# A change to a kernel

A Trainium2 kernel in Tile. Each change is traced through the code before it is run; then its result is given, and at the end why.

## The inputs

From the reference program:

~~~python
kernel_name = 'mk_conv_preact_d2_conv_nchw64_07db83'
~~~

The reference program's inputs, by name, type and shape:

~~~text
x: float32 [4, 64, 256, 256]
L0_conv_w_in: float32 [510, 64]
L0_conv_w_dw: float32 [170, 1, 3, 3]
L0_conv_fft_weight: float32 [170, 1, 1, 8, 5]
L0_conv_w_out: float32 [64, 170]
L1_conv_ln1_g: float32 [2, 64]
L1_conv_ln1_b: float32 [2, 64]
L1_conv_lam_re: float32 [2, 64]
L1_conv_lam_im: float32 [2, 64]
L1_conv_B_re: float32 [2, 64, 64]
L1_conv_B_im: float32 [2, 64, 64]
L1_conv_C_re: float32 [2, 64, 128]
L1_conv_C_im: float32 [2, 64, 128]
L1_conv_D: float32 [2, 64]
L1_conv_log_step: float32 [2, 64]
L1_conv_ln2_g: float32 [2, 64]
L1_conv_ln2_b: float32 [2, 64]
L1_conv_ff_enc: float32 [2, 64, 64]
L1_conv_ff_dec: float32 [2, 64, 64]
L1_conv_fusion_w: float32 [64, 128]
L1_conv_fusion_b: float32 [64]
~~~

## The kernel

This version passes the check below. Parts that the changes do not touch are left out, as marked.

~~~python
import math
from contextlib import ExitStack
import numpy as np
import concourse.bass as bass
import concourse.tile as tile
from concourse import mybir
from concourse._compat import with_exitstack
F32 = mybir.dt.float32
I32 = mybir.dt.int32
AF = mybir.ActivationFunctionType
ALU = mybir.AluOpType
PSUM = bass.MemoryType.PSUM
DRAM = bass.MemoryType.DRAM
C = 64
HID = 170
S = 256
P = 128
GROUPS = (64, 64, 42)
LN_EPS = 1e-5
GN_EPS = 1e-5
R0 = 8
NS0 = S // R0
R1 = 16
NS1 = S // R1
NCH = S * S // 16
SEG = 512
NSEG = NCH // SEG
def _layout(parts):
    at, n = {}, 0
    for name, width in parts:
        at[name] = (n, width)
        n += width
    return at, n
CONST_AT, CONST_N = _layout(
    [("ident", 128), ("swap", 128), ("nswap", 128), ("cen", 128), ("gm", 128), ("q2t", 128),
     ("qi2", 128), ("selt", 128), ("on2", 2), ("sgn", 1)]
)
W0_AT, W0_N = _layout([("gw", 384), ("ow", 384), ("wfr", 340), ("fwt", 170)])
PRM = ("lre", "lim", "lst", "d", "g1", "b1", "g2", "b2")
W1_AT, W1_N = _layout(
    [("bst", 64), ("bsw", 64), ("cf1", 64), ("cf2", 64), ("cb1", 64), ("cb2", 64),
     ("enc", 128), ("dec", 64), ("ft", 64)] + [(n, 1) for n in PRM] + [("fb", 1)]
)
def _constants():
    out = np.zeros((P, CONST_N), np.float64)
    def put(name, a):
        o, w = CONST_AT[name]
        out[: a.shape[0], o : o + w] = a
    eye = np.eye(P)
    swap = np.roll(eye, C, axis=0)
    put("ident", eye)
    put("swap", swap)
    put("nswap", -swap)
    put("cen", eye - np.kron(np.eye(2), np.full((C, C), 1.0 / C)))
    pair = np.kron(np.eye(C // 2), np.ones((2, 2)))
    put("gm", np.kron(np.ones((2, 2)), pair) / 4.0)
    put("on2", np.kron(np.eye(2), np.full((C, 1), 1.0 / C)))
    put("sgn", np.concatenate([-np.ones((C, 1)), np.ones((C, 1))]))
    r, c = np.meshgrid(np.arange(8), np.arange(8), indexing="ij")
    q, sel = [], []
    for k1 in range(8):
        for k2 in range(5):
            own = k1 in (0, 4) and k2 in (0, 4)
            if k2 in (0, 4) and k1 > 4:
                continue
            w = np.zeros(40)
            w[k1 * 5 + k2] += 0.5
            w[((8 - k1) % 8 if k2 in (0, 4) else k1) * 5 + k2] += 0.5
            ang = 2 * np.pi * (k1 * r + k2 * c) / 8
            q.append(np.cos(ang).ravel() / 8 * (1 if own else math.sqrt(2)))
            sel.append(w)
            if not own:
                q.append(np.sin(ang).ravel() / 8 * math.sqrt(2))
                sel.append(w)
    q, sel = np.array(q), np.array(sel)
    assert q.shape == (64, 64) and np.allclose(q @ q.T, np.eye(64))
    q = q.reshape(64, 8, 8)
    q2t = np.zeros((8, 2, 8, 2, 64))
    for pc in range(2):
        q2t[:, pc, :, pc, :] = q.transpose(1, 2, 0)
    q2t = q2t.reshape(128, 128)
    put("q2t", q2t)
    qi2 = q2t.reshape(4, 2, 16, 128).transpose(3, 1, 0, 2)
    put("qi2", qi2.reshape(128, 128))
    put("selt", np.concatenate([sel, sel]).T)
    return out.astype(np.float32)
@with_exitstack
def tile_kernel(ctx: ExitStack, tc: tile.TileContext, x, cst, w0, winp, wdwp, w1, out):
    nc = tc.nc
    nb = x.shape[0]
    def new(pool, shape, tag, bufs=None, dt=F32):
        return pool.tile(shape, dt, tag=tag, name=tag, **({} if bufs is None else {"bufs": bufs}))
    cpool = ctx.enter_context(tc.tile_pool(name="const", bufs=1))
    dpool = ctx.enter_context(tc.tile_pool(name="scratch", bufs=1, space=DRAM))
    gpool = ctx.enter_context(tc.tile_pool(name="gn", bufs=2))
    ct = new(cpool, [P, CONST_N], "ct")
    nc.sync.dma_start(out=ct, in_=cst)
    def con(name):
        o, w = CONST_AT[name]
        return ct[:, o : o + w]
    ident, swap, nswap = con("ident"), con("swap"), con("nswap")
    mhalf = new(cpool, [P, 32], "mhalf")
    nc.vector.memset(mhalf, -0.5)
    x1d = [new(dpool, [C, S, S], f"x1d{b}") for b in range(nb)]
    moments2 = [new(cpool, [P, 2], f"mv2_{b}") for b in range(nb)]
    def group_norm(mv, psum, tag, keep):
        ps = new(psum, [P, 512], tag)
        nc.tensor.matmul(ps[:, 0:1], lhsT=con("gm"), rhs=mv[:, 0:1], start=True, stop=True)
        nm = new(gpool, [P, 1], f"nm{keep}")
        nc.vector.tensor_scalar(nm, ps[:, 0:1], -1.0, None, ALU.mult)
        dev = new(gpool, [P, 1], "dev")
        nc.vector.tensor_tensor(dev, mv[:, 0:1], nm, ALU.add)
        var = new(gpool, [P, 1], "var")
        nc.vector.scalar_tensor_tensor(var, dev, dev, mv[:, 1:2], ALU.mult, ALU.add)
        ps2 = new(psum, [P, 512], tag)
        nc.tensor.matmul(ps2[:, 0:1], lhsT=con("gm"), rhs=var, start=True, stop=True)
        ve = new(gpool, [P, 1], "ve")
        nc.vector.tensor_scalar(ve, ps2[:, 0:1], GN_EPS, None, ALU.add)
        rs = new(gpool, [P, 1], f"rs{keep}")
        nc.gpsimd.tensor_tensor(rs, ve, mhalf[:, 0:1], ALU.pow)
        return nm, rs
    def normalise(o, i, nm, rs):
        nc.gpsimd.tensor_scalar(o, i, nm, rs, ALU.add, ALU.mult)
    with ExitStack() as l0:
        wp = l0.enter_context(tc.tile_pool(name="w0", bufs=1))
        ld = l0.enter_context(tc.tile_pool(name="ld0", bufs=2))
        wk = l0.enter_context(tc.tile_pool(name="wk0", bufs=2))
        pp = l0.enter_context(tc.tile_pool(name="ps0", bufs=2, space=PSUM))
        w0t = new(wp, [P, W0_N], "w0t")
        nc.sync.dma_start(out=w0t, in_=w0)
        def wt0(name):
            o, w = W0_AT[name]
            return w0t[:, o : o + w]
        gw = wt0("gw").rearrange("p (g m) -> p g m", g=3)
        ow = wt0("ow").rearrange("p (g m) -> p g m", g=3)
        sw = new(wp, [P, 18, P], "sw")
        with tc.tile_pool(name="prep0", bufs=1) as prep:
            dw = new(prep, [P, 18 * P], "dw")
            nc.sync.dma_start(out=sw.rearrange("p a b -> p (a b)"), in_=winp)
            nc.sync.dma_start(out=dw, in_=wdwp)
            nc.vector.tensor_tensor(sw.rearrange("p a b -> p (a b)"), sw.rearrange("p a b -> p (a b)"), dw, ALU.mult)
        wsp = new(wp, [P, 2, HID], "wsp")
        ps = new(pp, [P, 512], "f1", 1)
        nc.tensor.matmul(ps[:, :HID], lhsT=con("selt")[0:40, :], rhs=wt0("fwt")[0:40, :], start=True, stop=True)
        for k in range(2):
            nc.vector.tensor_copy(wsp[:, k, :], ps[:, :HID])
        def stat_chunk(b, s, stats):
            t = new(ld, [P, 4 * S], "sx", 3)
            for h in range(2):
                nc.sync.dma_start(
                    out=t[h * C : (h + 1) * C, :].rearrange("p (r w) -> p r w", r=4),
                    in_=x[b, :, h * 128 + s * 4 : h * 128 + s * 4 + 4, :],
                )
            for h in range(2):
                nc.vector.bn_stats(stats[:, 2 * s + h, :], t[:, h * 512 : (h + 1) * 512])
        out_stats = {}
        def load(b, s, nm, rs):
            if s == 0:
                out_stats[b] = new(wk, [P, 2 * NS0, 6], "stats2")
            r0 = s * R0
            er = new(ld, [P, 4, S], "er")
            pr = new(ld, [P, R0, 128], "pr")
            at = new(ld, [P, 5, S + 2], "at")
            for k in range(2):
                h = slice(k * C, (k + 1) * C)
                nc.sync.dma_start(out=pr[h], in_=x[b, :, r0 : r0 + R0, k * 128 : (k + 1) * 128])
            for k in range(2):
                h = slice(k * C, (k + 1) * C)
                lo = 1 if (s == 0 and k == 0) else 0
                hi = 4 if (s == NS0 - 1 and k == 1) else 5
                f = r0 - 1 + k + 2 * lo
                nc.sync.dma_start(out=at[h, lo:hi, 1 : S + 1], in_=x[b, :, f : f + 2 * (hi - lo) - 1 : 2, :])
                nc.sync.dma_start(out=er[h], in_=x[b, :, r0 + k : r0 + R0 : 2, :])
            pn = new(wk, [P, 8, R0, 16], "pn")
            normalise(pn, pr.rearrange("p r (j c) -> p j r c", c=16), nm, rs)
            nc.gpsimd.memset(at[:, :, 0 : S + 2 : S + 1], 0.0)
            lo, hi = (1 if s == 0 else 0), (4 if s == NS0 - 1 else 5)
            normalise(at[:, lo:hi, 1 : S + 1], at[:, lo:hi, 1 : S + 1], nm, rs)
            if s == 0:
                nc.gpsimd.memset(at[0:C, 0, 1 : S + 1], 0.0)
                normalise(at[C:P, 0, 1 : S + 1], at[C:P, 0, 1 : S + 1], nm[C:P], rs[C:P])
            if s == NS0 - 1:
                nc.gpsimd.memset(at[C:P, 4, 1 : S + 1], 0.0)
                normalise(at[0:C, 4, 1 : S + 1], at[0:C, 4, 1 : S + 1], nm[0:C], rs[0:C])
            en = new(wk, [P, 4, S], "en")
            normalise(en, er, nm, rs)
            hw = new(wk, [P, 8, 2, HID], "hw")
            return {"er": er, "at": at, "pn": pn, "en": en, "hw": hw, "b": b, "s": s, "stats2": out_stats[b]}
        def spec1(t, j):
            ps = new(pp, [P, 512], "f1", 1)
            nc.tensor.matmul(ps[:, : 2 * HID], lhsT=t["pn"][:, j].rearrange("p r c -> p (r c)"), rhs=wt0("wfr"), start=True, stop=True)
            hs = new(wk, [P, 2 * HID], "hs", 3)
            nc.scalar.copy(hs, ps[:, : 2 * HID])
            t["hs", j] = hs
        def spec2(t, j):
            ps = new(pp, [P, 512], "f2", 1)
            nc.tensor.matmul(ps[:, : 2 * HID], lhsT=con("q2t"), rhs=t.pop(("hs", j)), start=True, stop=True)
            nc.vector.tensor_tensor(
                t["hw"][:, j], ps[:, : 2 * HID].rearrange("p (k c) -> p k c", k=2), wsp, ALU.mult
            )
        def spectral(t):
            for j in range(8):
                spec1(t, j)
                if j:
                    spec2(t, j - 1)
                yield
            spec2(t, 7)
            yield
        def conv(t, half, g):
            c0 = half * 128
            ps = new(pp, [P, 4, 128], "sp")
            def tap(side, dx, first=False, last=False):
                nc.tensor.matmul(
                    ps, lhsT=sw[:, (g * 2 + side) * 3 + dx, :],
                    rhs=t["at"][:, side : side + 4, c0 + dx : c0 + dx + 128], start=first, stop=last,
                )
            tap(0, 0, first=True)
            n = GROUPS[g]
            for j in range(8):
                for o in range(2):
                    nc.tensor.matmul(
                        ps[o * C : o * C + n, :, j * 16 : (j + 1) * 16],
                        lhsT=t["hw"][:, j, half, g * C : g * C + n],
                        rhs=con("qi2")[:, o * C : (o + 1) * C].rearrange("p (m c) -> p m c", m=4),
                        start=False, stop=False,
                    )
            for side, dx in ((0, 1), (0, 2), (1, 0), (1, 1)):
                tap(side, dx)
            tap(1, 2, last=True)
            pg = new(pp, [P, 4, 128], "gate")
            nc.tensor.matmul(pg, lhsT=gw[:, g, :], rhs=t["en"][:, :, c0 : c0 + 128], start=True, stop=True)
            ge = new(wk, [P, 4, 128], "ge")
            nc.scalar.activation(ge, pg, AF.Gelu)
            fu = new(wk, [P, 4, 128], "fu")
            nc.vector.tensor_tensor(fu, ps, ge, ALU.mult)
            t["fu", half, g] = fu
        def project(t, half, g):
            if g == 0:
                t["po"] = new(pp, [P, 4, 128], "po")
            po = t["po"]
            nc.tensor.matmul(po, lhsT=ow[:, g, :], rhs=t.pop(("fu", half, g)), start=(g == 0), stop=(g == 2))
            if g < 2:
                return
            if half == 0:
                t["x1"] = new(wk, [P, 4, S], "x1")
            c0 = half * 128
            o = t["x1"][:, :, c0 : c0 + 128]
            nc.vector.tensor_tensor(o, po, t["er"][:, :, c0 : c0 + 128], ALU.add)
            nc.vector.bn_stats(t["stats2"][:, 2 * t["s"] + half, :], o)
            if half == 1:
                if t["s"] == NS0 - 1:
                    moments(moments2[t["b"]], t["stats2"])
                r0 = t["s"] * R0
                for k in range(2):
                    nc.sync.dma_start(
                        out=x1d[t["b"]][:, r0 + k : r0 + R0 : 2, :], in_=t["x1"][k * C : (k + 1) * C]
                    )
        def moments(mv, stats):
            nc.vector.bn_aggr(mv, stats.rearrange("p a b -> p (a b)"))
            return mv
        stats1 = new(wk, [P, 2 * NS0, 6], "stats1")
        for s in range(NS0):
            stat_chunk(0, s, stats1)
        norm = group_norm(moments(new(gpool, [P, 2], "mv"), stats1), pp, "gate", "1")
        cur = load(0, 0, *norm)
        for _ in spectral(cur):
            pass
        lag = None
        nxt_stats = None
        for b in range(nb):
            for s in range(NS0):
                if b + 1 < nb:
                    if s == 0:
                        nxt_stats = new(wk, [P, 2 * NS0, 6], "stats1")
                    stat_chunk(b + 1, s, nxt_stats)
                if s + 1 < NS0:
                    nxt = load(b, s + 1, *norm)
                elif b + 1 < nb:
                    norm = group_norm(moments(new(gpool, [P, 2], "mv"), nxt_stats), pp, "gate", "1")
                    nxt = load(b + 1, 0, *norm)
                else:
                    nxt = None
                steps = spectral(nxt) if nxt is not None else iter(())
                for half in range(2):
                    for g in range(3):
                        conv(cur, half, g)
                        if lag is not None:
                            project(*lag)
                        lag = (cur, half, g)
                        for _ in range(1 if g else 2):
                            next(steps, None)
                for _ in steps:
                    pass
                cur = nxt
        project(*lag)
    NA, NB = (16, 8), (33, 25)
    wda = [new(dpool, [P, NA[d] * P], f"wda{d}") for d in range(2)]
    wdb = [new(dpool, [P, NB[d] * P], f"wdb{d}") for d in range(2)]
    fxd = [new(dpool, [NS1, 2, P, 8 * S], f"fxd{b}") for b in range(nb)]
    prm = [new(cpool, [P, 9], f"prm{d}") for d in range(2)]
    decay = [new(cpool, [P, 1], f"decay{d}") for d in range(2)]
# ... lines 302 to 306 left out
    TS, TT, STT = nc.vector.tensor_scalar, nc.vector.tensor_tensor, nc.vector.scalar_tensor_tensor
    MAGIC = 12582912.0
    def par(d, name):
        k = (PRM + ("fb",)).index(name)
        return prm[d][:, k : k + 1]
    with ExitStack() as l1w:
        sp = l1w.enter_context(tc.tile_pool(name="prep1", bufs=1))
        pp = l1w.enter_context(tc.tile_pool(name="psw", bufs=4, space=PSUM))
        n_tmp = [0]
        def tmp(n=1, dt=F32):
            n_tmp[0] += 1
            return new(sp, [P, n], f"tmp{n_tmp[0]}", None, dt)
        def exp(v):
            a, n, r, p = tmp(), tmp(), tmp(), tmp()
# ... lines 321 to 337 left out
        def sincos(v):
# ... lines 339 to 342 left out
            rest = 2 * math.pi - 6.28125
            mid = float(np.float32(round(rest * 2**21) / 2**21))
            STT(r, n, -mid, r, ALU.mult, ALU.add)
            STT(r, n, -(rest - mid), r, ALU.mult, ALU.add)
# ... lines 347 to 353 left out
        def cmul(o_r, o_i, a_r, a_i, b_r, b_i):
            n = a_r.shape[-1]
            u, v = new(sp, [P, 256], "cm_u"), new(sp, [P, 256], "cm_v")
            TS(u[:, :n], a_i, b_i, None, ALU.mult)
            TS(v[:, :n], a_i, b_r, None, ALU.mult)
            STT(o_r, a_r, b_r, u[:, :n], ALU.mult, ALU.subtract)
            STT(o_i, a_r, b_i, v[:, :n], ALU.mult, ALU.add)
        def mul(a, b):
            o = tmp()
            TT(o, a, b, ALU.mult)
            return o
# ... lines 365 to 367 left out
        for d in range(2):
            wt = new(sp, [P, W1_N], "w1t")
            nc.sync.dma_start(out=wt, in_=w1[d])
            def w(name):
                o, n = W1_AT[name]
                return wt[:, o : o + n]
# ... lines 374 to 383 left out
            TT(step[d], mag, mag, ALU.mult)
            pr, pi = new(sp, [P, 17], "pr"), new(sp, [P, 17], "pi")
            nc.vector.memset(pr[:, 0:1], 1.0)
            nc.vector.memset(pi[:, 0:1], 0.0)
            nc.vector.tensor_copy(pr[:, 1:2], lbr)
            nc.vector.tensor_copy(pi[:, 1:2], lbi)
            for n in (1, 2, 4, 8):
                o = slice(n + 1, 2 * n + 1)
                cmul(pr[:, o], pi[:, o], pr[:, 1 : n + 1], pi[:, 1 : n + 1], pr[:, n : n + 1], pi[:, n : n + 1])
            nr, den, di = tmp(), mul(lre, lre), tmp()
            TS(nr, lbr, -1.0, None, ALU.add)
# ... lines 395 to 400 left out
            qr, qi = mul(qr, di), mul(qi, di)
            wr, wi = new(sp, [P, 17], "wr"), new(sp, [P, 17], "wi")
            cmul(wr, wi, pr, pi, qr, qi)
            def cols(tag):
                return new(sp, [P, 8], tag + "r"), new(sp, [P, 8], tag + "i")
            er, ei = new(sp, [P, 9], "pher"), new(sp, [P, 9], "phei")
            nc.vector.memset(er[:, 0:1], 1.0)
            nc.vector.memset(ei[:, 0:1], 0.0)
            cmul(er[:, 1:2], ei[:, 1:2], cs, sn, cs, sn)
            for n in (1, 2, 4):
                o = slice(n + 1, 2 * n + 1)
                cmul(er[:, o], ei[:, o], er[:, 1 : n + 1], ei[:, 1 : n + 1], er[:, n : n + 1], ei[:, n : n + 1])
            (e1r, e1i), (e2r, e2i), (ar, ai), (br, bi) = cols("ea"), cols("eb"), cols("ca"), cols("cb")
            cmul(e1r, e1i, er[:, 0:8], ei[:, 0:8], lbr, lbi)
            cmul(e2r, e2i, e1r, e1i, lbr, lbi)
            eneg = new(sp, [P, 8], "eneg")
            TS(eneg, ei[:, 1:9], -1.0, None, ALU.mult)
            cmul(ar, ai, er[:, 1:9], eneg, qr, qi)
            cmul(br, bi, ar, ai, lbr, lbi)
            (sr, si_), (dr, di_) = cols("su"), cols("di")
            for o, w_, op in ((sr, wr, ALU.add), (si_, wi, ALU.add), (dr, wr, ALU.subtract), (di_, wi, ALU.subtract)):
                TT(o, w_[:, 15:7:-1], w_[:, 0:8], op)
                TS(o, o, 0.5, None, ALU.mult)
# ... lines 424 to 433 left out
            ur, ui = r, i
            turns = new(sp, [P, 2, SEG], "turns")
            co, si = turns[:, 0], turns[:, 1]
            nc.vector.memset(co[:, 0:1], 1.0)
            nc.vector.memset(si[:, 0:1], 0.0)
            n = 1
            while n < SEG:
# ... lines 441 to 444 left out
                n *= 2
            TS(si, si, con("sgn"), None, ALU.mult)
            nc.sync.dma_start(out=turnd[d], in_=turns)
            su = tmp()
            TT(su, ui, con("sgn"), ALU.mult)
            TS(rot[d], ident, ur, None, ALU.mult)
            STT(rot[d], nswap, su, rot[d], ALU.mult, ALU.add)
            bsw = new(sp, [P, C], "bsw")
            TS(bsw, w("bsw"), con("sgn"), None, ALU.mult)
            u = new(sp, [P, C], "gu")
            def gmat(o, r, i):
                TS(u, w("bst"), r, None, ALU.mult)
                STT(o, bsw, i, u, ALU.mult, ALU.add)
            gx, gl = new(sp, [P, 7, C], "gx"), new(sp, [P, 7, C], "gl")
            gs, gd = new(sp, [P, 8, C], "gs"), new(sp, [P, 8, C], "gd")
            gb = new(sp, [P, 2, C], "gb")
            for j in range(7):
                gmat(gx[:, j], ar[:, j : j + 1], ai[:, j : j + 1])
# ... lines 463 to 466 left out
            for j in range(2):
                gmat(gb[:, j], wr[:, j : j + 1], wi[:, j : j + 1])
            wta = new(sp, [P, 16, P], "wta")
            wtb = new(sp, [P, 33, P], "wtb")
            def turned(o, *halves):
                ps = new(pp, [P, 512], "pw")
                for h, m in enumerate(halves):
                    nc.tensor.matmul(ps[h * C : (h + 1) * C, :P], lhsT=m, rhs=ident, start=True, stop=True)
                nc.vector.tensor_copy(o, ps[:, :P])
            for k, g in enumerate((gs, gd)):
                if d == 1:
                    for r in range(4):
                        turned(wta[:, k * 4 + r], g[:, 2 * r], g[:, 2 * r + 1])
                else:
                    for q in range(8):
                        turned(wta[:, k * 8 + q], g[:, q], g[:, q])
            nc.sync.dma_start(out=wda[d], in_=wta[:, : NA[d]].rearrange("p a b -> p (a b)"))
            for j in range(7):
                if d == 1:
                    turned(wtb[:, j], *((gl[:, j], gx[:, j]) if j < 4 else (gx[:, j], gl[:, j])))
                else:
                    turned(wtb[:, j], gl[:, j], gl[:, j])
                    turned(wtb[:, 7 + j], gx[:, j], gx[:, j])
            at_w = 7 if d == 1 else 14
            at_e = 9 if d == 1 else 17
            e0 = new(sp, [P, 2, C], "e0")
            c1, c2 = new(sp, [P, C], "c1"), new(sp, [P, C], "c2")
            for f, (n1, n2) in enumerate((("cf1", "cf2"), ("cb1", "cb2"))):
                TS(c1, w(n1), con("sgn"), -2.0, ALU.mult, ALU.mult)
                TS(c2, w(n2), -2.0, None, ALU.mult)
                def emat(o, r, i):
                    TS(u, c1, r, None, ALU.mult)
                    STT(o, c2, i, u, ALU.mult, ALU.add)
                emat(e0[:, f, :], pr[:, 0:1], pi[:, 0:1])
                for j in range(8):
                    for p, (r, i) in enumerate(((e1r, e1i), (e2r, e2i))):
                        h = 1 - p if (d == 1 and j >= 4) else p
                        emat(wtb[:, at_e + 8 * f + j, h * C : (h + 1) * C], r[:, j : j + 1], i[:, j : j + 1])
            dd = new(sp, [P, P], "dd")
            TS(dd, ident, par(d, "d"), None, ALU.mult)
            def inner(ps, hi, ho, kind):
                terms = ((0, 0), (0, 1)) if kind == 0 else ((1, kind - 1),)
                for n, (j, f) in enumerate(terms):
                    nc.tensor.matmul(
                        ps[hi * C : (hi + 1) * C, ho * C : (ho + 1) * C], lhsT=gb[:, j], rhs=e0[:, f, :],
                        start=(n == 0), stop=(n == len(terms) - 1),
                    )
# ... lines 514 to 550 left out
    stp = ctx.enter_context(tc.tile_pool(name="states", bufs=1))
# ... lines 552 to 556 left out
    def rows_of(s):
        for k in range(2):
            for hi in range(2):
                yield slice(k * C, (k + 1) * C), slice(4 * hi, 4 * hi + 4), s * R1 + 8 * hi + (k ^ hi)
    def along_columns(t, off, s):
        return t[:, off : off + NCH].rearrange("p (g q s) -> p s q g", g=16, q=16)[:, s]
    def along_rows(t, off, s, hi):
        o = off + s * S + hi * 128
        v = t[:, o : o + 128].rearrange("p (r k g) -> p k r g", r=4, k=2)
        return v[:, ::-1] if hi else v
    def variance(psv, i, sq):
        for k in range(4):
            nc.tensor.matmul(
                psv[:, (i * 4 + k) * 2 : (i * 4 + k) * 2 + 2], lhsT=sq[:, k * P : (k + 1) * P],
                rhs=con("on2"), start=True, stop=True,
            )
    def rstd(wk, psv):
        ve, r = new(wk, [P, 32], "ve"), new(wk, [P, 32], "rs")
        nc.vector.tensor_scalar(ve, psv[:, :32], LN_EPS, None, ALU.add)
        nc.gpsimd.tensor_tensor(r, ve, mhalf, ALU.pow)
        w = new(wk, [P, 32, C], "rw", 1)
        nc.vector.tensor_copy(w, r.unsqueeze(2).to_broadcast([P, 32, C]))
        return w
    def spread(ps, r, i):
        for k in range(4):
            n = (i * 4 + k) * 2
            nc.tensor.transpose(ps[:, k * P : (k + 1) * P], r[:, n : n + 2].rearrange("p a c -> p (a c)"), ident)
    def pass_a(b):
        with ExitStack() as es:
            wp = es.enter_context(tc.tile_pool(name="wa", bufs=1))
            ld = es.enter_context(tc.tile_pool(name="lda", bufs=2))
            wk = es.enter_context(tc.tile_pool(name="wka", bufs=2))
            pp = es.enter_context(tc.tile_pool(name="psa", bufs=2, space=PSUM))
# ... lines 590 to 599 left out
            def load(s):
                t = new(ld, [P, 8, S], "x")
                for h, r, row in rows_of(s):
                    nc.sync.dma_start(out=t[h, r], in_=x1d[b][:, row : row + 7 : 2, :])
                return t
# ... lines 605 to 689 left out
    def scan():
        with ExitStack() as es:
            wk = es.enter_context(tc.tile_pool(name="wks", bufs=3))
            pp = es.enter_context(tc.tile_pool(name="pss", bufs=2, space=PSUM))
            wp = es.enter_context(tc.tile_pool(name="ws", bufs=1))
# ... lines 695 to 699 left out
            def view(d, f, k):
                if f == 0:
                    return sf[d][:, 1 + k * SEG : 1 + (k + 1) * SEG]
                return sb[d][:, NCH - (k + 1) * SEG : NCH - k * SEG][:, ::-1]
            def turn(v, d, mat, tag):
                t1, t2 = new(wk, [P, SEG], f"{tag}1"), new(wk, [P, SEG], f"{tag}2")
                nc.vector.tensor_tensor(t1, v, turns[d][:, 0], ALU.mult)
                nc.gpsimd.tensor_tensor(t2, v, turns[d][:, 1], ALU.mult)
                ps = new(pp, [P, SEG], f"p{tag}")
                nc.tensor.matmul(ps, lhsT=ident, rhs=t1, start=True, stop=False)
                nc.tensor.matmul(ps, lhsT=mat, rhs=t2, start=False, stop=True)
                return ps
            todo = [(k, d, f) for k in range(NSEG) for d, f in chains]
            turned, scanned = {}, {}
            def step_scan(k, d, f):
                y = new(wk, [P, SEG], "y")
                nc.vector.tensor_tensor_scan(
                    y, decay[d].to_broadcast([P, SEG]), turned.pop((k, d, f)), init[d, f] if k else 0.0, ALU.mult, ALU.add
                )
                if k + 1 < NSEG:
                    ps = new(pp, [P, 512], "pi")
                    nc.tensor.matmul(ps[:, 0:1], lhsT=rot[d], rhs=y[:, SEG - 1 : SEG], start=True, stop=True)
                    init[d, f] = new(wk, [P, 1], f"in{d}{f}", 2)
                    nc.vector.tensor_copy(init[d, f], ps[:, 0:1])
                scanned[k, d, f] = y
            def step_back(k, d, f):
                ps = turn(scanned.pop((k, d, f)), d, nswap, "o")
                nc.scalar.copy(view(d, f, k), ps)
# ... lines 728 to 735 left out
    def pass_b(b):
        with ExitStack() as es:
            wp = es.enter_context(tc.tile_pool(name="wb", bufs=1))
            ld = es.enter_context(tc.tile_pool(name="ldb", bufs=2))
            wk = es.enter_context(tc.tile_pool(name="wkb", bufs=2))
            pp = es.enter_context(tc.tile_pool(name="psb", bufs=2, space=PSUM))
# ... lines 742 to 744 left out
            def load(s, d):
                fx = new(ld, [P, 8 * S], "fx", 3)
                nc.sync.dma_start(out=fx, in_=fxd[b][s, d])
                return fx
            def load_acc(s):
                t = new(ld, [P, 8, S], "acc", 2)
                for h, r, row in rows_of(s):
                    nc.sync.dma_start(out=t[h, r], in_=x1d[b][:, row : row + 7 : 2, :])
                return t
            def both(j, last):
                return slice(j, last + 1 - j, last - 2 * j) if 2 * j < last else slice(j, last - 1 - j, last - 2 * j)
            def carry(u):
                d, s = u["d"], u["s"]
                u["st"] = st = new(wk, [P, 8, 512], "st")
                if d == 1:
                    for f, t in enumerate((sf[1], sb[1])):
                        nc.scalar.copy(st[:, 0, f * 256 : (f + 1) * 256].rearrange("p (q g) -> p q g", q=16), along_columns(t, f, s))
                    return
                v = st[:, 0].rearrange("p (k f r g) -> p f k r g", k=2, f=2, r=8)
                for f, t in enumerate((sf[0], sb[0])):
                    for hi in range(2):
                        nc.scalar.copy(v[:, f, :, 4 * hi : 4 * hi + 4], along_rows(t, f, s, hi))
# ... lines 767 to 826 left out
            def centre(u, i):
                ps = new(pp, [P, 512], "px", 3)
                nc.tensor.matmul(ps, lhsT=con("cen"), rhs=u.pop(("xr", i)), start=True, stop=True)
                xc, sq = new(wk, [P, 512], "xc", 6), new(wk, [P, 512], "sq")
                nc.scalar.copy(xc, ps)
                nc.scalar.activation(sq, ps, AF.Square)
                u["xc", i], u["sq", i] = xc, sq
            def moment(u, i):
                if i == 0:
                    u["pv"] = new(pp, [P, 512], "pv", 1)
                variance(u["pv"], i, u.pop(("sq", i)))
                if i == 3:
                    u["r"] = rstd(wk, u["pv"])
            def scale(u, i):
                ps = new(pp, [P, 512], "px", 3)
                spread(ps, u["r"], i)
                z = new(wk, [P, 512], "z")
                nc.vector.tensor_tensor(z, u.pop(("xc", i)), ps, ALU.mult)
                u["z", i] = z
# ... lines 846 to 867 left out
            def unit(n):
                s, d = order[n]
                units.append({"s": s, "d": d, "fx": load(s, d)})
# ... lines 871 to 899 left out
def _arrays(i):
# ... lines 901 to 903 left out
    def at0(name):
        o, w = W0_AT[name]
        return w0[:, o : o + w]
    gw, ow = at0("gw").reshape(2, C, 3, 2, C), at0("ow").reshape(2, C, 3, 2, C)
    wfr = at0("wfr").reshape(2, C, 2, HID)
    winp = np.zeros((2, C, 3, 2, 3, 2, C), np.float32)
    wdwp = np.zeros((2, C, 3, 2, 3, 2, C), np.float32)
# ... lines 911 to 929 left out
    for d in range(2):
        def put(name, *halves):
            o, w = W1_AT[name]
            for h, a in enumerate(halves):
                w1[d, h * C : (h + 1) * C, o : o + w] = a
# ... lines 935 to 952 left out
def kernel(**inputs):
# ... lines 954 to 957 left out
    for name, a in _arrays(inputs).items():
        arrays[f"in_{name}_dram"] = a
        args.append(nc.dram_tensor(f"in_{name}_dram", a.shape, mybir.dt.from_np(a.dtype), kind="ExternalInput").ap())
    shape = arrays["in_x_dram"].shape
    args.append(nc.dram_tensor("out_0_dram", shape, F32, kind="ExternalOutput").ap())
# ... lines 963 to 967 left out
~~~

## The check

Each version is built for the chip and then run in the instruction-level simulator with its race detector on. The run must end, and the outputs must be finite and agree with the reference within bounds. A version can fail by a data race, a semaphore race, a deadlock, NaN or inf, wrong values, a read of memory that it has not written, or a refusal by the build. The simulator fills memory that was never written with NaN and refuses most reads of bytes that still belong to an earlier tile. Tile gives a tile its slot at its first write; tiles of one tag take their slots in the order in which the code first writes them, while other ready work may be reordered; a deadlock over slots is found when the kernel is built.

## Change 1, to the kernel above

~~~diff
--- before.py
+++ after.py
@@ -33,7 +33,7 @@
     return at, n
 CONST_AT, CONST_N = _layout(
     [("ident", 128), ("swap", 128), ("nswap", 128), ("cen", 128), ("gm", 128), ("q2t", 128),
-     ("qi2", 128), ("selt", 128), ("on2", 2), ("sgn", 1)]
+     ("qi2", 128), ("qa", 64), ("selt", 128), ("on2", 2), ("sgn", 1)]
 )
 W0_AT, W0_N = _layout([("gw", 384), ("ow", 384), ("wfr", 340), ("fwt", 170)])
 PRM = ("lre", "lim", "lst", "d", "g1", "b1", "g2", "b2")
@@ -74,13 +74,11 @@
                 sel.append(w)
     q, sel = np.array(q), np.array(sel)
     assert q.shape == (64, 64) and np.allclose(q @ q.T, np.eye(64))
-    q = q.reshape(64, 8, 8)
-    q2t = np.zeros((8, 2, 8, 2, 64))
+    put("q2t", np.kron(np.eye(2), q.T))
+    put("qa", np.concatenate([q, q]))
+    qi2 = np.zeros((2, 64, 2, 4, 2, 8))
     for pc in range(2):
-        q2t[:, pc, :, pc, :] = q.transpose(1, 2, 0)
-    q2t = q2t.reshape(128, 128)
-    put("q2t", q2t)
-    qi2 = q2t.reshape(4, 2, 16, 128).transpose(3, 1, 0, 2)
+        qi2[pc, :, :, :, pc] = q.reshape(64, 4, 2, 8).transpose(0, 2, 1, 3)
     put("qi2", qi2.reshape(128, 128))
     put("selt", np.concatenate([sel, sel]).T)
     return out.astype(np.float32)
@@ -103,8 +101,9 @@
     nc.vector.memset(mhalf, -0.5)
     x1d = [new(dpool, [C, S, S], f"x1d{b}") for b in range(nb)]
     moments2 = [new(cpool, [P, 2], f"mv2_{b}") for b in range(nb)]
-    def group_norm(mv, psum, tag, keep):
-        ps = new(psum, [P, 512], tag)
+    def group_norm(mv, psum, tag, keep, bank=(512,)):
+        ps = new(psum, [P, *bank], tag)
+        ps = ps[:, 0] if len(bank) > 1 else ps
         nc.tensor.matmul(ps[:, 0:1], lhsT=con("gm"), rhs=mv[:, 0:1], start=True, stop=True)
         nm = new(gpool, [P, 1], f"nm{keep}")
         nc.vector.tensor_scalar(nm, ps[:, 0:1], -1.0, None, ALU.mult)
@@ -112,7 +111,8 @@
         nc.vector.tensor_tensor(dev, mv[:, 0:1], nm, ALU.add)
         var = new(gpool, [P, 1], "var")
         nc.vector.scalar_tensor_tensor(var, dev, dev, mv[:, 1:2], ALU.mult, ALU.add)
-        ps2 = new(psum, [P, 512], tag)
+        ps2 = new(psum, [P, *bank], tag)
+        ps2 = ps2[:, 0] if len(bank) > 1 else ps2
         nc.tensor.matmul(ps2[:, 0:1], lhsT=con("gm"), rhs=var, start=True, stop=True)
         ve = new(gpool, [P, 1], "ve")
         nc.vector.tensor_scalar(ve, ps2[:, 0:1], GN_EPS, None, ALU.add)
@@ -125,7 +125,8 @@
         wp = l0.enter_context(tc.tile_pool(name="w0", bufs=1))
         ld = l0.enter_context(tc.tile_pool(name="ld0", bufs=2))
         wk = l0.enter_context(tc.tile_pool(name="wk0", bufs=2))
-        pp = l0.enter_context(tc.tile_pool(name="ps0", bufs=2, space=PSUM))
+        pp = l0.enter_context(tc.tile_pool(name="ps0", bufs=1, space=PSUM))
+        pt = l0.enter_context(tc.tile_pool(name="ps0t", bufs=2, space=PSUM))
         w0t = new(wp, [P, W0_N], "w0t")
         nc.sync.dma_start(out=w0t, in_=w0)
         def wt0(name):
@@ -133,17 +134,42 @@
             return w0t[:, o : o + w]
         gw = wt0("gw").rearrange("p (g m) -> p g m", g=3)
         ow = wt0("ow").rearrange("p (g m) -> p g m", g=3)
-        sw = new(wp, [P, 18, P], "sw")
+        ga, oa = new(wp, [P, P], "ga"), new(wp, [P, C], "oa")
+        for h in range(2):
+            p = slice(h * C, (h + 1) * C)
+            nc.vector.tensor_copy(ga[p].rearrange("p (g m) -> p g m", g=2), gw[p, 0:2, p])
+            nc.vector.tensor_copy(oa[p], ow[p, h, p])
+        sw = new(wp, [P, 3, 3, P], "sw")
+        xb = new(wp, [P, P], "xb")
+        taps = new(wp, [P, 9], "taps")
         with tc.tile_pool(name="prep0", bufs=1) as prep:
-            dw = new(prep, [P, 18 * P], "dw")
-            nc.sync.dma_start(out=sw.rearrange("p a b -> p (a b)"), in_=winp)
+            wi, dw = new(prep, [P, 18 * P], "wi"), new(prep, [P, 18 * P], "dw")
+            nc.sync.dma_start(out=wi, in_=winp)
             nc.sync.dma_start(out=dw, in_=wdwp)
-            nc.vector.tensor_tensor(sw.rearrange("p a b -> p (a b)"), sw.rearrange("p a b -> p (a b)"), dw, ALU.mult)
-        wsp = new(wp, [P, 2, HID], "wsp")
-        ps = new(pp, [P, 512], "f1", 1)
-        nc.tensor.matmul(ps[:, :HID], lhsT=con("selt")[0:40, :], rhs=wt0("fwt")[0:40, :], start=True, stop=True)
-        for k in range(2):
-            nc.vector.tensor_copy(wsp[:, k, :], ps[:, :HID])
+            wv, dv = (t.rearrange("p (g s x o n) -> p g s x o n", g=3, s=2, x=3, o=2) for t in (wi, dw))
+            lo, hi, every = slice(0, C), slice(C, P), slice(0, P)
+            for g in range(2):
+                for kind, p, side, o in ((0, every, 0, 0), (1, every, 1, 1), (2, lo, 1, 0), (2, hi, 0, 1)):
+                    nc.vector.tensor_tensor(
+                        sw[p, kind, :, g * C : (g + 1) * C], wv[p, g, side, :, o, :], dv[p, g, side, :, o, :], ALU.mult
+                    )
+            nc.vector.memset(xb, 0.0)
+            for o, p in enumerate((lo, hi)):
+                nc.vector.tensor_copy(xb[p, p], wv[p, 2, 0, 0, o, :])
+            wdv = wdwp.rearrange("p (g s x o n u) -> p g s x o n u", g=3, s=2, x=3, o=2, u=1)
+            for dy in range(3):
+                for dx in range(3):
+                    for k in range(2):
+                        nc.sync.dma_start(
+                            out=taps[k * C : (k + 1) * C, dy * 3 + dx : dy * 3 + dx + 1],
+                            in_=wdv[(dy % 2) * C, 2, dy // 2, dx, 0],
+                        )
+        wsp = new(wp, [P, HID], "wsp")
+        ps = new(pt, [P, 2, 512], "two")
+        nc.tensor.matmul(ps[:, 0, :HID], lhsT=con("selt")[0:40, :], rhs=wt0("fwt")[0:40, :], start=True, stop=True)
+        nc.vector.tensor_copy(wsp, ps[:, 0, :HID])
+        fr = new(pp, [P, 4, 128], "fr")
+        nc.vector.memset(fr, 0.0)
         def stat_chunk(b, s, stats):
             t = new(ld, [P, 4 * S], "sx", 3)
             for h in range(2):
@@ -153,14 +179,14 @@
                 )
             for h in range(2):
                 nc.vector.bn_stats(stats[:, 2 * s + h, :], t[:, h * 512 : (h + 1) * 512])
-        out_stats = {}
+        out_stats, last_at = {}, {}
         def load(b, s, nm, rs):
             if s == 0:
                 out_stats[b] = new(wk, [P, 2 * NS0, 6], "stats2")
             r0 = s * R0
-            er = new(ld, [P, 4, S], "er")
+            er = new(ld, [P, 4, S], "er", 3)
             pr = new(ld, [P, R0, 128], "pr")
-            at = new(ld, [P, 5, S + 2], "at")
+            at = new(ld, [P, 5, S + 2], "at", 3)
             for k in range(2):
                 h = slice(k * C, (k + 1) * C)
                 nc.sync.dma_start(out=pr[h], in_=x[b, :, r0 : r0 + R0, k * 128 : (k + 1) * 128])
@@ -171,8 +197,8 @@
                 f = r0 - 1 + k + 2 * lo
                 nc.sync.dma_start(out=at[h, lo:hi, 1 : S + 1], in_=x[b, :, f : f + 2 * (hi - lo) - 1 : 2, :])
                 nc.sync.dma_start(out=er[h], in_=x[b, :, r0 + k : r0 + R0 : 2, :])
-            pn = new(wk, [P, 8, R0, 16], "pn")
-            normalise(pn, pr.rearrange("p r (j c) -> p j r c", c=16), nm, rs)
+            pn = new(wk, [P, 16, R0, 8], "pn")
+            normalise(pn, pr.rearrange("p r (j c) -> p j r c", c=8), nm, rs)
             nc.gpsimd.memset(at[:, :, 0 : S + 2 : S + 1], 0.0)
             lo, hi = (1 if s == 0 else 0), (4 if s == NS0 - 1 else 5)
             normalise(at[:, lo:hi, 1 : S + 1], at[:, lo:hi, 1 : S + 1], nm, rs)
@@ -184,66 +210,144 @@
                 normalise(at[0:C, 4, 1 : S + 1], at[0:C, 4, 1 : S + 1], nm[0:C], rs[0:C])
             en = new(wk, [P, 4, S], "en")
             normalise(en, er, nm, rs)
-            hw = new(wk, [P, 8, 2, HID], "hw")
-            return {"er": er, "at": at, "pn": pn, "en": en, "hw": hw, "b": b, "s": s, "stats2": out_stats[b]}
-        def spec1(t, j):
-            ps = new(pp, [P, 512], "f1", 1)
-            nc.tensor.matmul(ps[:, : 2 * HID], lhsT=t["pn"][:, j].rearrange("p r c -> p (r c)"), rhs=wt0("wfr"), start=True, stop=True)
-            hs = new(wk, [P, 2 * HID], "hs", 3)
-            nc.scalar.copy(hs, ps[:, : 2 * HID])
-            t["hs", j] = hs
-        def spec2(t, j):
-            ps = new(pp, [P, 512], "f2", 1)
-            nc.tensor.matmul(ps[:, : 2 * HID], lhsT=con("q2t"), rhs=t.pop(("hs", j)), start=True, stop=True)
+            xat, xen = new(wk, [P, 5, S + 2], "xat"), new(wk, [P, 4, S + 2], "xen")
+            for t in (xat, xen):
+                nc.gpsimd.memset(t[:, :, 0 : S + 2 : S + 1], 0.0)
+            return {
+                "er": er, "at": at, "pn": pn, "en": en, "b": b, "s": s, "stats2": out_stats[b], "xat": xat, "xen": xen,
+                "hw": new(wk, [P, 2, 8, HID], "hw"),
+            }
+        TRIPLES = ((0, 3), (3, 6), (6, 8))
+        def spec1(t, i):
+            j0, j1 = TRIPLES[i]
+            ps = new(pt, [P, 2, 512], "two")
+            for j in range(j0, j1):
+                for h in range(2):
+                    p = slice(h * C, (h + 1) * C)
+                    nc.tensor.matmul(
+                        ps[:, h, (j - j0) * HID : (j - j0 + 1) * HID],
+                        lhsT=t["pn"][p, 2 * j : 2 * j + 2].rearrange("p j r c -> p (j r c)"),
+                        rhs=wt0("wfr")[p, h * HID : (h + 1) * HID], start=True, stop=True,
+                    )
+            n = (j1 - j0) * HID
+            hs = new(wk, [P, 2, 3 * HID], "hs")
+            nc.scalar.copy(hs[:, :, :n], ps[:, :, :n])
+            t["hs", i] = hs
+        def spec2(t, i):
+            j0, j1 = TRIPLES[i]
+            n = (j1 - j0) * HID
+            hs = t.pop(("hs", i))
+            ps = new(pt, [P, 2, 512], "two")
+            for h in range(2):
+                nc.tensor.matmul(ps[:, h, :n], lhsT=con("q2t"), rhs=hs[:, h, :n], start=True, stop=True)
+            for h in range(2):
+                nc.vector.tensor_tensor(
+                    t["hw"][:, h, j0:j1], ps[:, h, :n].rearrange("p (j c) -> p j c", c=HID),
+                    wsp.unsqueeze(1).to_broadcast([P, j1 - j0, HID]), ALU.mult,
+                )
+        def inputs_b(t, name, src, lo):
+            ps = new(pt, [P, 2, 512], "two").rearrange("p q (r c) -> p (q r) c", c=S)
+            for i in range(2):
+                nc.tensor.matmul(ps[:, 2 * i : 2 * i + 2], lhsT=xb, rhs=src[:, 2 * i : 2 * i + 2], start=True, stop=True)
+            nc.scalar.copy(t[name][:, lo : lo + 4, 1 : S + 1], ps)
+        def pairs_b(t):
+            b, s = t["b"], t["s"]
+            if s == 0:
+                ps = new(pt, [P, 2, 512], "two").rearrange("p q (r c) -> p (q r) c", c=S)
+                nc.tensor.matmul(ps[:, 0], lhsT=xb, rhs=t["at"][:, 0, 1 : S + 1], start=True, stop=True)
+                nc.scalar.copy(t["xat"][:, 0, 1 : S + 1], ps[:, 0])
+            else:
+                nc.scalar.copy(t["xat"][:, 0], last_at[b][:, 4])
+            inputs_b(t, "xat", t["at"][:, 1:5, 1 : S + 1], 1)
+            last_at[b] = t["xat"]
+        def conv_a(t, half):
+            c0 = half * 128
+            pg = new(pt, [P, 2, 512], "two")
+            gv = pg.rearrange("p q (m k c) -> p q k m c", k=2, c=64)
+            for turn in range(2):
+                for h in range(2):
+                    p, q = slice(h * C, (h + 1) * C), h ^ turn
+                    nc.tensor.matmul(
+                        gv[:, q, h], lhsT=ga[p], rhs=t["en"][p, :, c0 + q * 64 : c0 + (q + 1) * 64], start=True, stop=True
+                    )
+            ge = new(wk, [P, 1024], "ge")
+            nc.scalar.activation(ge, pg.rearrange("p q x -> p (q x)"), AF.Gelu)
+            ps = new(pp, [P, 2, 8, 64], "sp")
+            pv = ps.rearrange("p q (m k) c -> p q k m c", k=2)
+            for dx in range(3):
+                for k in range(2):
+                    for q in range(2):
+                        c = c0 + q * 64 + dx
+                        nc.tensor.matmul(
+                            pv[:, q, k], lhsT=sw[:, k, dx, :], rhs=t["at"][:, k : k + 4, c : c + 64],
+                            start=(dx == 0), stop=False,
+                        )
+            for jj in range(4):
+                for turn in range(2):
+                    for q in range(2):
+                        pc, j = q ^ turn, jj + 4 * q
+                        p = slice(pc * C, (pc + 1) * C)
+                        nc.tensor.matmul(
+                            ps[:, q, :, jj * 16 + pc * 8 : jj * 16 + pc * 8 + 8], lhsT=t["hw"][p, half, j, 0:128],
+                            rhs=con("qa")[p].rearrange("p (r c) -> p r c", r=8), start=False, stop=False,
+                        )
+            for dx in range(3):
+                for turn in range(2):
+                    for k in range(2):
+                        p, q = slice(k * C, (k + 1) * C), k ^ turn
+                        c = c0 + q * 64 + dx
+                        nc.tensor.matmul(
+                            pv[:, q, k], lhsT=sw[p, 2, dx, :], rhs=t["at"][p, 1 - k : 5 - k, c : c + 64],
+                            start=False, stop=(dx == 2),
+                        )
+            fu = new(wk, [P, 2, 8, 64], "fu", 3)
             nc.vector.tensor_tensor(
-                t["hw"][:, j], ps[:, : 2 * HID].rearrange("p (k c) -> p k c", k=2), wsp, ALU.mult
+                fu.rearrange("p q r c -> p (q r c)"), ps.rearrange("p q r c -> p (q r c)"), ge, ALU.mult
             )
-        def spectral(t):
-            for j in range(8):
-                spec1(t, j)
-                if j:
-                    spec2(t, j - 1)
-                yield
-            spec2(t, 7)
-            yield
-        def conv(t, half, g):
-            c0 = half * 128
-            ps = new(pp, [P, 4, 128], "sp")
-            def tap(side, dx, first=False, last=False):
-                nc.tensor.matmul(
-                    ps, lhsT=sw[:, (g * 2 + side) * 3 + dx, :],
-                    rhs=t["at"][:, side : side + 4, c0 + dx : c0 + dx + 128], start=first, stop=last,
-                )
-            tap(0, 0, first=True)
-            n = GROUPS[g]
+            t["fu", half] = fu
+        def inverse_b(t, half):
+            if half == 0:
+                t["acc"] = new(wk, [P, 4, S], "acc", 1)
+            n = HID - 128
             for j in range(8):
                 for o in range(2):
                     nc.tensor.matmul(
-                        ps[o * C : o * C + n, :, j * 16 : (j + 1) * 16],
-                        lhsT=t["hw"][:, j, half, g * C : g * C + n],
+                        fr[o * C : o * C + n, :, j * 16 : (j + 1) * 16], lhsT=t["hw"][:, half, j, 128:HID],
                         rhs=con("qi2")[:, o * C : (o + 1) * C].rearrange("p (m c) -> p m c", m=4),
-                        start=False, stop=False,
+                        start=True, stop=True,
                     )
-            for side, dx in ((0, 1), (0, 2), (1, 0), (1, 1)):
-                tap(side, dx)
-            tap(1, 2, last=True)
-            pg = new(pp, [P, 4, 128], "gate")
-            nc.tensor.matmul(pg, lhsT=gw[:, g, :], rhs=t["en"][:, :, c0 : c0 + 128], start=True, stop=True)
-            ge = new(wk, [P, 4, 128], "ge")
-            nc.scalar.activation(ge, pg, AF.Gelu)
-            fu = new(wk, [P, 4, 128], "fu")
-            nc.vector.tensor_tensor(fu, ps, ge, ALU.mult)
-            t["fu", half, g] = fu
-        def project(t, half, g):
-            if g == 0:
-                t["po"] = new(pp, [P, 4, 128], "po")
-            po = t["po"]
-            nc.tensor.matmul(po, lhsT=ow[:, g, :], rhs=t.pop(("fu", half, g)), start=(g == 0), stop=(g == 2))
-            if g < 2:
-                return
+            c0 = half * 128
+            nc.vector.scalar_tensor_tensor(
+                t["acc"][:, :, c0 : c0 + 128], t["xat"][:, 0:4, c0 : c0 + 128], taps[:, 0:1], fr, ALU.mult, ALU.add
+            )
+        def gate_b(t):
+            ps = new(pt, [P, 2, 512], "two").rearrange("p q (r c) -> p (q r) c", c=S)
+            for i in range(2):
+                nc.tensor.matmul(ps[:, 2 * i : 2 * i + 2], lhsT=gw[:, 2, :], rhs=t["en"][:, 2 * i : 2 * i + 2, :], start=True, stop=True)
+            t["geb"] = new(wk, [P, 4, S], "geb")
+            nc.scalar.activation(t["geb"], ps, AF.Gelu)
+        def tap_b(t, k):
+            dy, dx = k // 3, k % 3
+            src = (t["xat"][:, 0:4], t["xen"], t["xat"][:, 1:5])[dy]
+            nc.vector.scalar_tensor_tensor(
+                t["acc"], src[:, :, dx : dx + S], taps[:, k : k + 1], t["acc"], ALU.mult, ALU.add
+            )
+        def fuse_b(t):
+            t["fub"] = new(wk, [P, 4, S], "fub", 1)
+            nc.vector.tensor_tensor(t["fub"], t["acc"], t["geb"], ALU.mult)
+        def project(t, half):
+            po = new(pp, [P, 4, 128], "po")
+            c0 = half * 128
+            nc.tensor.matmul(po, lhsT=ow[:, 2, :], rhs=t["fub"][:, :, c0 : c0 + 128], start=True, stop=False)
+            fu = t.pop(("fu", half)).rearrange("p q (m k) c -> p q k m c", k=2)
+            for q in range(2):
+                for k in range(2):
+                    nc.tensor.matmul(
+                        po[k * C : (k + 1) * C, :, q * 64 : (q + 1) * 64], lhsT=oa, rhs=fu[:, q, k],
+                        start=False, stop=(q == 1),
+                    )
             if half == 0:
                 t["x1"] = new(wk, [P, 4, S], "x1")
-            c0 = half * 128
             o = t["x1"][:, :, c0 : c0 + 128]
             nc.vector.tensor_tensor(o, po, t["er"][:, :, c0 : c0 + 128], ALU.add)
             nc.vector.bn_stats(t["stats2"][:, 2 * t["s"] + half, :], o)
@@ -258,14 +362,32 @@
         def moments(mv, stats):
             nc.vector.bn_aggr(mv, stats.rearrange("p a b -> p (a b)"))
             return mv
+        def norm_of(stats):
+            return group_norm(moments(new(gpool, [P, 2], "mv"), stats), pt, "two", "1", (2, 512))
+        def prepare(t):
+            spec1(t, 0)
+            yield
+            pairs_b(t)
+            spec2(t, 0)
+            yield
+            spec1(t, 1)
+            yield
+            inputs_b(t, "xen", t["en"], 0)
+            spec2(t, 1)
+            yield
+            spec1(t, 2)
+            gate_b(t)
+            yield
+            spec2(t, 2)
+            yield
         stats1 = new(wk, [P, 2 * NS0, 6], "stats1")
         for s in range(NS0):
             stat_chunk(0, s, stats1)
-        norm = group_norm(moments(new(gpool, [P, 2], "mv"), stats1), pp, "gate", "1")
+        norm = norm_of(stats1)
         cur = load(0, 0, *norm)
-        for _ in spectral(cur):
+        for _ in prepare(cur):
             pass
-        lag = None
+        prev = None
         nxt_stats = None
         for b in range(nb):
             for s in range(NS0):
@@ -276,23 +398,35 @@
                 if s + 1 < NS0:
                     nxt = load(b, s + 1, *norm)
                 elif b + 1 < nb:
-                    norm = group_norm(moments(new(gpool, [P, 2], "mv"), nxt_stats), pp, "gate", "1")
+                    norm = norm_of(nxt_stats)
                     nxt = load(b + 1, 0, *norm)
                 else:
                     nxt = None
-                steps = spectral(nxt) if nxt is not None else iter(())
-                for half in range(2):
-                    for g in range(3):
-                        conv(cur, half, g)
-                        if lag is not None:
-                            project(*lag)
-                        lag = (cur, half, g)
-                        for _ in range(1 if g else 2):
-                            next(steps, None)
+                steps = prepare(nxt) if nxt is not None else iter(())
+                inverse_b(cur, 0)
+                conv_a(cur, 0)
+                next(steps, None)
+                next(steps, None)
+                inverse_b(cur, 1)
+                for k in (1, 2, 3, 4):
+                    tap_b(cur, k)
+                if prev is not None:
+                    project(prev, 0)
+                next(steps, None)
+                conv_a(cur, 1)
+                for k in (5, 6):
+                    tap_b(cur, k)
+                next(steps, None)
+                if prev is not None:
+                    project(prev, 1)
+                for k in (7, 8):
+                    tap_b(cur, k)
+                fuse_b(cur)
                 for _ in steps:
                     pass
-                cur = nxt
-        project(*lag)
+                prev, cur = cur, nxt
+        for half in range(2):
+            project(prev, half)
     NA, NB = (16, 8), (33, 25)
     wda = [new(dpool, [P, NA[d] * P], f"wda{d}") for d in range(2)]
     wdb = [new(dpool, [P, NB[d] * P], f"wdb{d}") for d in range(2)]
~~~

### Trace

1. The diff, hunk by hunk.
- Constants: `qa` (64 columns) added; `q2t`, `qi2` rebuilt for 8×8 patches stacked by `pc`.
- `group_norm` gains `bank`, so it can use a `[P, 2, 512]` PSUM tile.
- PSUM pools: `pp` drops to `bufs=1`; new `pt`, `bufs=2`, tag "two".
- Weights: new `ga`, `oa`, `xb`, `taps`; `sw` becomes `[P,3,3,P]`; `wsp` `[P,HID]`; PSUM `fr`, zeroed once.
- `load`: `er`, `at` get 3 slots; `pn` is `[P,16,8,8]`; new `xat`, `xen`; `hw` is `[P,2,8,HID]`.
- `spec1`/`spec2` work in triples; new `inputs_b`, `pairs_b`, `conv_a`, `inverse_b`, `gate_b`, `tap_b`, `fuse_b`; `project` rewritten.
- Main loop: `prepare` replaces `spectral`; `project` lags one strip.

2. The body of `_arrays` that fills `winp`, `wdwp` and `w0` is left out; the weight contents are not judged.

3. PSUM space. `fr` 1 bank, "sp" `[P,2,8,64]` = 4096 B = 2 banks, "po" 1 bank, "two" 2 × 2 banks. That is 8 of 8, and it fits.

4. SBUF bytes per partition. `ld` 12288+12288+8192+15480 = 48248. `wk` 116080 (`hw` alone 2 × 10880). `wp` 11716, `prep` 18432, `ct` and `mhalf` 4492. The sum is 198968, about 194 KiB against about 208 KiB usable. The small tiles still uncounted face a 13 KiB margin.

5. Slots: can a first write wait for ever?
- `er`: in trip s, strip s−1 is read by `project(prev, …)`, s is held, s+1 loads. Three live, `bufs` 3.
- `fu`: (s−1,0), (s−1,1), (s,0) are live; `project(prev, 0)` frees one before `conv_a(cur, 1)` writes the fourth.
- `fub` (1 slot): `fuse_b(cur)` follows `project(prev, 1)`. `acc` (1 slot): the previous `fuse_b` precedes `inverse_b(cur, 0)`.
- `xat` (2 slots): the memset for s+1 needs the slot of s−1, whose last readers, `tap_b` and the copy `last_at[b][:, 4]`, were written in trip s−1.
- `geb`, `hs`, "two": each tile is consumed before the second next of its tag is written.
No cycle appears.

6. Unwritten reads. `xat` columns 0 and 257 come from the memset, rows 1..4 from `inputs_b`, row 0 from `pairs_b`. For s>0, row 4 of the previous strip is image row r0−1 on the low half and r0 on the high half, which equals row 0 of this strip. `inverse_b` writes `fr` partitions 0..41 and 64..105; the rest hold the zeros of `nc.vector.memset(fr, 0.0)`. `hs[:, :, :n]` is read only up to `n`. `acc` half 1 is written by `inverse_b(cur, 1)` before `tap_b(cur, 1)`. Every read has its writer.

7. Operands. Moving sizes: 170 in `spec1`, 510 or 340 in `spec2`, 2×256 in `inputs_b` and `gate_b`, each inside one bank. The VectorE ops on `ps`, `fr`, `po` take one PSUM input each. GpSimd touches only SBUF. The `sw`, `ga`, `oa`, `xb` ops use the same `p` on all operands.

8. Row tiles in `spec1`. `p = slice(h * C, …)` makes K=64 matmuls on row tile 0 or 64, and the output is `ps[:, h, …]`. Tile 0 always writes the first bank and tile 64 the second, so the two never meet.

9. Row tiles in the gate of `conv_a`. `p, q = slice(h * C, (h + 1) * C), h ^ turn`, output `gv[:, q, h]`, where `q` selects the bank of `pg`. In issue order:
- turn 0, h 0: rows 0..63 → bank 0
- turn 0, h 1: rows 64..127 → bank 1
- turn 1, h 0: rows 0..63 → bank 1
- turn 1, h 1: rows 64..127 → bank 0
Does anything separate the second from the third? Both write bank 1 on all 128 partitions (`ga[p]` has 128 columns), 256 columns each, from different row tiles. They are neighbours on TensorE and belong to one tile `pg`, so Tile gives them queue order and no semaphore. The Trainium skill, "TensorE: Matmul & The Clock Gate", states that matmuls on distinct row groups start a few ns apart and run concurrently; program order of start and end does not keep them apart. The Trainium skill, "PSUM — Partial Sum Buffer", states that different row tiles may not access one bank at once, that software must synchronise them, and that disjoint columns do not help. Nothing in these lines does so. This is a bank conflict in the very first `conv_a(cur, 0)`.

10. The same pattern recurs on "sp". Spectral loop, jj=0: (q0, pc0), (q1, pc1), (q0, pc1), (q1, pc0); the third writes bank 0 from rows 64..127 two instructions after rows 0..63 did. Last tap loop, dx=0: (k0,q0), (k1,q1), (k0,q1), (k1,q0); the second and third share bank 1 as direct neighbours. Each is unguarded in the same way.

11. Accumulation flags on "sp". `pv[:, q, k]` places k=0 and k=1 in interleaved columns of bank q, and `start=(dx == 0)` holds for both. Bank 0: (dx0,k0) clears the bits, writes, sets k0's bits. (dx0,k1) starts again and clears the whole bank's bits on all four quadrants, k0's included. (dx1,k0) has no start, finds its bits clear and overwrites. The same happens in bank 1. The even rows lose the dx=0 term of `sw[:, 0]`, two of nine taps, for 128 hidden channels in every strip. On the chip the values stay finite and are wrong.

12. Other groups. `project` opens with a full-bank `start=True` on `po`; the four `oa` matmuls have K=128, differ only by column tile, and add onto set bits. `inverse_b`, `spec1` and the gate use `start=True, stop=True` throughout, so cleared bits cost nothing there. `group_norm` writes `ps[:, 0][:, 0:1]` and reads that column only.

13. Removed code. `spectral`, `conv` and tags "f1", "f2", "gate" carried only Tile's data dependencies. `prepare` yields six times, four are pulled in the trip and `for _ in steps` drains the rest before `cur = nxt`, so `hw`, `xen` and `geb` are complete when read.

14. Weighing. Space, slots and first writes hold, so the build is expected to succeed. At least two faults remain. The row-tile bank conflict of step 9 lacks any ordering on every schedule and is reached in strip 0, before "sp" is written. The lost taps of step 11 are equally certain. The run is forecast to stop on the bank conflict in `pg`. A pass is very unlikely.

Verdict before the run: it fails with a data race (chance of passing: 3 in 100).

### Result

The version failed with a data race.

~~~text
PsumBankConflict: PSUM bank conflict (core 0): PE WRITE(two_444) and the earlier PE WRITE(two_444) both use PSUM bank 7, partitions 0-31, and nothing orders them: the earlier instruction is PE instruction #46 and engine PE is only synchronized with PE instructions through #41. PSUM collision: two Tensor Engine matmuls from different row tiles (stationary operands at SBUF partitions 64 and 0, tiling mode 64x128) write the same PSUM bank quadrant (partitions 0-127 and 0-127) without ordering. The PE array runs different row tiles of one tiling mode concurrently; on trn2 this is NRT error 1004 (PSUM_COLLISION) at 4 or more fp32 columns per matmul and silently wrong sums at 1-2 columns.
Prior Instruction I-446 :  PE Matmult out=[dt.float32@two_444_set+576:[[1024, 128], [128, 4], [1, 64]]] in=[dt.float32@en_337_set+65600:[[1024, 64], [256, 4], [1, 64]], dt.float32@ga_92_set+8192:[[128, 64], [1, 128]]] start_tensor_calc=True stop_tensor_calc=True tile_size=(64, 128) tile_position=(64, 0) 
Current Instruction I-447 :  PE Matmult out=[dt.float32@two_444_set+512:[[1024, 128], [128, 4], [1, 64]]] in=[dt.float32@en_337_set+64:[[1024, 64], [256, 4], [1, 64]], dt.float32@ga_92_set:[[128, 64], [1, 128]]] start_tensor_calc=True stop_tensor_calc=True tile_size=(64, 128) tile_position=(0, 0) 
~~~

## Why change 1 failed

Another version passed the same check. Against the failing version:

~~~diff
--- before.py
+++ after.py
@@ -263,43 +263,57 @@
         def conv_a(t, half):
             c0 = half * 128
             pg = new(pt, [P, 2, 512], "two")
-            gv = pg.rearrange("p q (m k c) -> p q k m c", k=2, c=64)
-            for turn in range(2):
-                for h in range(2):
-                    p, q = slice(h * C, (h + 1) * C), h ^ turn
-                    nc.tensor.matmul(
-                        gv[:, q, h], lhsT=ga[p], rhs=t["en"][p, :, c0 + q * 64 : c0 + (q + 1) * 64], start=True, stop=True
-                    )
-            ge = new(wk, [P, 1024], "ge")
-            nc.scalar.activation(ge, pg.rearrange("p q x -> p (q x)"), AF.Gelu)
+            for k in range(2):
+                p = slice(k * C, (k + 1) * C)
+                nc.tensor.matmul(pg[:, k], lhsT=ga[p], rhs=t["en"][p, :, c0 : c0 + 128], start=True, stop=True)
+            ge = new(wk, [P, 2, 8, 64], "ge")
+            for k in range(2):
+                nc.scalar.activation(
+                    ge[:, :, k::2].rearrange("p q m c -> p m q c"), pg[:, k].rearrange("p (m q c) -> p m q c", m=4, q=2), AF.Gelu
+                )
             ps = new(pp, [P, 2, 8, 64], "sp")
             pv = ps.rearrange("p q (m k) c -> p q k m c", k=2)
-            for dx in range(3):
+            def pairs(dx):
                 for k in range(2):
                     for q in range(2):
                         c = c0 + q * 64 + dx
                         nc.tensor.matmul(
                             pv[:, q, k], lhsT=sw[:, k, dx, :], rhs=t["at"][:, k : k + 4, c : c + 64],
-                            start=(dx == 0), stop=False,
+                            start=(dx == 0 and k == 0), stop=False,
                         )
-            for jj in range(4):
-                for turn in range(2):
-                    for q in range(2):
-                        pc, j = q ^ turn, jj + 4 * q
-                        p = slice(pc * C, (pc + 1) * C)
-                        nc.tensor.matmul(
-                            ps[:, q, :, jj * 16 + pc * 8 : jj * 16 + pc * 8 + 8], lhsT=t["hw"][p, half, j, 0:128],
-                            rhs=con("qa")[p].rearrange("p (r c) -> p r c", r=8), start=False, stop=False,
-                        )
-            for dx in range(3):
-                for turn in range(2):
+            def halves(turn):
+                ins = []
+                for dx in range(3):
                     for k in range(2):
                         p, q = slice(k * C, (k + 1) * C), k ^ turn
                         c = c0 + q * 64 + dx
-                        nc.tensor.matmul(
+                        ins.append(nc.tensor.matmul(
                             pv[:, q, k], lhsT=sw[p, 2, dx, :], rhs=t["at"][p, 1 - k : 5 - k, c : c + 64],
-                            start=False, stop=(dx == 2),
+                            start=False, stop=False,
+                        ))
+                for jj in range(4):
+                    for pc in range(2):
+                        p, q = slice(pc * C, (pc + 1) * C), pc ^ turn
+                        ins.append(nc.tensor.matmul(
+                            ps[:, q, :, jj * 16 + pc * 8 : jj * 16 + pc * 8 + 8], lhsT=t["hw"][p, half, jj + 4 * q, 0:128],
+                            rhs=con("qa")[p].rearrange("p (r c) -> p r c", r=8), start=False, stop=(turn == 1 and jj == 3),
+                        ))
+                return ins
+            def after(later, earlier):
+                for l in later:
+                    for e in earlier:
+                        tc.add_manual_dep(
+                            l.ins, e.ins.name, mybir.DependencyInfo(mybir.DependencyClass.Sync, mybir.DependencyReason.DATA),
+                            reason="banks change hands",
                         )
+            pairs(0)
+            first = halves(0)
+            seen = nc.gpsimd.memset(new(wk, [P, 1], "seen"), 0.0)
+            after([seen], first[-2:])
+            pairs(1)
+            pairs(2)
+            second = halves(1)
+            after(second[:2], [seen])
             fu = new(wk, [P, 2, 8, 64], "fu", 3)
             nc.vector.tensor_tensor(
                 fu.rearrange("p q r c -> p (q r c)"), ps.rearrange("p q r c -> p (q r c)"), ge, ALU.mult
~~~

The gate loop of `conv_a` swaps banks between row tiles: `p, q = slice(h * C, (h + 1) * C), h ^ turn`. I-446 is turn 0, h 1: output offset 576 = 512 + 64, `en` offset 65600 = 64·1024 + 64, tile (64, 0). I-447 is turn 1, h 0: offset 512, tile (0, 0). Both write the second bank of `pg` (bank 7), back to back, in half 0, likely strip 0, with only queue order between them. The rule comes from the message and the Trainium skill, "PSUM — Partial Sum Buffer", which agree: different row tiles of one tiling mode must not write one bank quadrant unsynchronised, here even at disjoint columns. At 256 columns each, a chip would raise error 1004 (not run).

The repair cures it. `nc.tensor.matmul(pg[:, k], lhsT=ga[p], …)` gives each row tile its own bank. On "sp", where the same swap stood, `halves(turn)` holds each row tile to one bank, and `after([seen], first[-2:])` with `after(second[:2], [seen])` puts Sync dependencies at the handover.

The trace's second fault, two starts per bank, is absent from the passing version: `start=(dx == 0 and k == 0)`. Its wrong values were not run.

The trace in hindsight. The forecast was right. Step 9 decided it, naming the exact pair: its second and third matmuls are I-446 and I-447. The result settles step 14's doubt whether the detector would catch the conflict, and the successful build confirms steps 3 to 5 on space and slots. Steps 10 and 11 were not reached by the run; the passing version changes both places. Step 11's "two of nine taps" rested partly on the left-out `_arrays`, and step 9's "very first `conv_a(cur, 0)`" is likely, the message fixing half 0.

To carry over. When a change splits matmuls into K=64 row tiles, list the bank each one writes in issue order: each row tile of one tiling mode needs its own bank or quadrant, or a wait or an explicit drain wherever a bank quadrant passes from one row tile to the other.
